# A change to a kernel

A Trainium2 kernel in raw Bass. Each change is traced through the code before it is run; then its result is given, and at the end why.

## The inputs

From the reference program:

~~~python
kernel_name = 'mk_adj_ffn_d2_adj_r2_9bbc05'
~~~

The reference program's inputs, by name, type and shape:

~~~text
x: float32 [4096, 128]
adj: float32 [4096, 4096]
L0_gnn_W: float32 [128, 128]
L0_ffn_W_fx: float32 [512, 128]
L0_ffn_b_fx: float32 [512]
L0_ffn_W_x: float32 [512, 128]
L0_ffn_b_x: float32 [512]
L0_ffn_W_slice: float32 [64, 64]
L0_ffn_b_slice: float32 [64]
L0_ffn_temperature: float32 [1, 8, 1, 1]
L0_ffn_hy_in_w: float32 [1168, 512]
L0_ffn_hy_conv_w: float32 [640, 3]
L0_ffn_hy_conv_b: float32 [640]
L0_ffn_hy_dt_bias: float32 [8]
L0_ffn_hy_A_log: float32 [8]
L0_ffn_hy_D: float32 [8]
L0_ffn_hy_fcD_w: float32 [8, 512]
L0_ffn_hy_norm_w: float32 [512]
L0_ffn_hy_out_w: float32 [512, 512]
L0_ffn_out_w: float32 [128, 512]
L0_ffn_out_b: float32 [128]
L1_gnn_h0: float32 [4096, 128]
L1_gnn_a: float32 [256, 1]
L1_gnn_temp: float32 [5]
L1_ffn_route_id: int32 [64]
L1_ffn_Wi: float32 [256, 128]
L1_ffn_bi: float32 [256]
L1_ffn_Wr: float32 [2, 16, 256, 256]
L1_ffn_br: float32 [2, 16, 256]
L1_ffn_Ws: float32 [2, 1, 256, 256]
L1_ffn_bs: float32 [2, 1, 256]
L1_ffn_Wo: float32 [128, 256]
L1_ffn_bo: float32 [128]
~~~

## The kernel

This version passes the check below. Parts that the changes do not touch are left out, as marked.

~~~python
from contextlib import ExitStack
import numpy as np
import concourse.bass as bass
from concourse import mybir
# ... lines 5 to 10 stand in the diff
AX = mybir.AxisListType
RMAX = bass.bass_isa.ReduceOp.max
P = 128
N = 4096
F = 128
NT = N // P
BANK = 512
NB = N // BANK
HALF = N // 2
EPS = 1e-5
H = 8
G = 64
HG = H * G
DI = 512
NS = 64
NPROJ = 2 * DI + 2 * NS + 2 * H
CH = 6
NE = 16
HID = 256
KH = HID // P
# ... lines 31 to 36 stand in the diff
    def __call__(self, ins):
        self.n += 1
        ins.then_inc(self.sem, 1)
        self.eng.wait_ge(self.sem, self.turn + self.n)
    def enter(self, i, per):
        self.start, self.per, self.turn = self.n, per, i * per
    def leave(self, turns):
        assert self.n - self.start == self.per, (self.n - self.start, self.per)
        self.n, self.turn = self.start + self.per * turns, 0
class Core:
    def __init__(self, nc, args, out):
        self.nc, self.args, self.out = nc, args, out
    def stage(self, name):
        return Stage(self, name)
class Stage:
    def __init__(self, core, name):
        self.core, self.nc, self.name, self.ctx = core, core.nc, name, ExitStack()
# ... lines 54 to 57 left out
    def sb(self, name, shape, dt=F32):
        return self.ctx.enter_context(self.nc.sbuf_tensor(f"{self.name}_{name}", shape, dt))
    def ps(self, name, shape, dt=F32):
        return self.ctx.enter_context(self.nc.psum_tensor(f"{self.name}_{name}", shape, dt))
    def sem(self, name):
        return self.core.ctx.enter_context(self.nc.semaphore(f"{self.name}_{name}"))
# ... lines 64 to 71 left out
def column(ap, t):
    return ap[:, bass.ds(t, 1), :].rearrange("p a f -> p (a f)")
def token_statistics(nc, dve, own, stats, mean, var_eps, x=None):
# ... lines 75 to 86 left out
    nc.vector.tensor_scalar(mean[:, :], mean[:, :], 0.5, None, ALU.mult)
    own(nc.vector.scalar_tensor_tensor(out=m2_o, in0=mean_o, scalar=F / 4, in1=mean_o, op0=ALU.mult, op1=ALU.mult))
    own(nc.vector.tensor_tensor(m2_e, m2_e, m2_o, ALU.add))
    own(nc.vector.tensor_scalar(var_eps[:, :], m2_e, 1.0 / F, EPS, ALU.mult, ALU.add))
# ... lines 91 to 110 stand in the diff
    own(nc.vector.tensor_copy(parts[1], rest))
    own(nc.vector.tensor_tensor(rest, rest, parts[1], ALU.subtract))
    own(nc.vector.tensor_copy(parts[2], rest))
class SliceWeights:
    def __init__(self, core, st):
        self.core = core
        words = core.mask[:, NT - 4:NT, :].rearrange("p t n -> p (t n)").bitcast(F32)
        at = 0
# ... lines 119 to 130 left out
        self.rest = take(1, width)
        self.parts = take(1, 3 * width // 2).bitcast(BF16).rearrange("p (k n) -> p k n", k=3)
# ... lines 133 to 145 left out
    def move(self, queue):
        queue.wait_ge(self.split, 1)
        for k in range(3):
            queue.dma_start(self.core.bias3[k:k + 1, :], self.parts[:, k, :]).then_inc(self.moved, 16)
        queue.wait_ge(self.moved, 48)
    def multiply(self, pe):
        nc, acc = self.core.nc, self.core.acc
# ... lines 153 to 158 left out
    def finish(self, dve, own):
        core, nc, acc, row = self.core, self.core.nc, self.core.acc, self.row
# ... lines 161 to 173 left out
def gcn_propagate(core, st):
# ... lines 175 to 178 left out
    cols = st.sb("cols", [P, 4, HALF])
    slices = SliceWeights(core, st)
    made = st.sem("made")
# ... lines 182 to 189 left out
    scale = st.sb("scale", [P, 2])
# ... lines 191 to 194 left out
    cols_masked = st.sem("cols_masked")
# ... lines 196 to 199 left out
    dve_own = st.sem("dve_own")
    pe_own = st.sem("pe_own")
    with st.block() as block:
        @block.gpsimd
        def _(pool):
            constants(core, pool, made)
            slices.move(pool)
        @block.sync
        def _(sp):
            sp.dma_start(core.x[:, :, :], natural(core.args["x"])).then_inc(x_in, 16)
            slices.load(sp)
            with sp.Fori(0, NT // 2) as i:
                for b in range(2):
# ... lines 213 to 216 left out
                    for h in range(2):
                        sp.wait_ge(cols_masked, 2 * t + h + 1)
                        sp.wait_ge(cols_used, 2 * t + h + 1)
                        sp.dma_start(cols[:, 2 * b + h, :], adj_cols[t, h]).then_inc(cols_in[2 * b + h], 16)
        @block.scalar
        def _(act):
            act.sem_inc(rows_summed, 2)
            with act.Fori(0, NT // 2) as i:
                for b in range(2):
                    t = 2 * i + b
                    for h in range(2):
                        act.wait_ge(rows_in[h], 16 * (t + 1))
                        nc.scalar.activation(rows[:, h, :], rows[:, h, :], ACT.Copy,
                                             accum_out=half_sum[:, b, h:h + 1]).then_inc(rows_summed, 1)
                    act.wait_ge(var_ready, t + 1)
                    nc.scalar.activation(root[:, b:b + 1], var_sum[:, b:b + 1], ACT.Sqrt).then_inc(root_ready, 1)
        @block.vector
        def _(dve):
            own = Chain(dve, dve_own)
            dve.sem_inc(cols_masked, 4)
# ... lines 237 to 243 left out
            with dve.Fori(0, NT // 2) as i:
                own.enter(i, 4)
                for b in range(2):
# ... lines 247 to 253 left out
                    own(nc.vector.reciprocal(scale[:, b:b + 1], root[:, b:b + 1]))
                    dve.wait_ge(cols_used, 2 * t + 2)
                    nc.vector.tensor_scalar(y[:, b, :], column(core.x, t), mean[:, bass.ds(t, 1)],
                                            scale[:, b:b + 1], ALU.subtract, ALU.mult).then_inc(y_ready, 1)
# ... lines 258 to 264 stand in the diff
            acc = core.acc
            pe.sem_inc(cols_used, 4)
            slices.multiply(pe)
            pe.wait_ge(slices.read, 1)
# ... lines 269 to 285 left out
def gcn_finish(core, st):
# ... lines 287 to 300 left out
    with st.block() as block:
        @block.sync
        def _(sp):
            sp.dma_start(w[:, :], core.args["L0_gnn_W"]).then_inc(w_in, 16)
        @block.scalar
        def _(act):
            nc.scalar.activation(d_root[:, :], core.rowsum[:, :], ACT.Sqrt).then_inc(rooted, 1)
            def evacuate(k, b):
                act.wait_ge(projected, k + 1)
                nc.scalar.activation(evac[:, b, :], core.acc[:, bass.ds(k, 1), :].rearrange("p a f -> p (a f)"),
                                     ACT.Copy).then_inc(evacuated, 1)
            def scale(k, b):
# ... lines 313 to 356 left out
def slice_gather(core, st):
# ... lines 358 to 368 left out
    inv = st.sb("inv", [P, 2, 2 * H])
# ... lines 370 to 374 left out
    turned = st.sem("turned")
# ... lines 376 to 384 left out
    dve_own = st.sem("dve_own")
# ... lines 386 to 391 left out
    def steps(eng, step, own=None, per=0):
# ... lines 393 to 481 left out
            def turn(u, m):
                pe.wait_ge(normed, u + 1)
                for q in range(2):
                    ins = nc.tensor.transpose(xnT_ps[:, m % 2, q, :], xn[:, m, q, 0:F], core.ident[:, :])
                ins.then_inc(turned, 1)
# ... lines 487 to 557 left out
    inv = st.sb("inv", [P, 4])
# ... lines 559 to 589 left out
    dve_own = st.sem("dve_own")
    with st.block() as block:
        @block.sync
        def _(sp):
            sp.dma_start(hy_outT[:, :, :], a["L0_ffn_hy_out_wT"].rearrange("(k p) n -> p k n", p=P)).then_inc(loaded, 16)
        @block.gpsimd
        def _(pool):
            nc.gpsimd.memset(gt[:, :], 0.0)
            nc.gpsimd.memset(lt[:, :], 0.0).then_inc(masks, 1)
            pool.wait_ge(masks, 1)
            nc.gpsimd.affine_select(out=gt[:, :], in_=gt[:, :], compare_op=ALU.is_ge, fill=1.0,
                                    base=0, pattern=[[1, G]], channel_multiplier=-1)
            nc.gpsimd.affine_select(out=lt[:, :], in_=lt[:, :], compare_op=ALU.is_ge, fill=1.0,
                                    base=0, pattern=[[-1, G]], channel_multiplier=1).then_inc(masks, 1)
# ... lines 604 to 780 left out
def slice_scatter(core, st):
# ... lines 782 to 787 left out
    turned = st.sem("turned")
# ... lines 789 to 796 left out
    with st.block() as block:
        @block.sync
        def _(sp):
            with sp.Fori(0, turns) as i:
                for b in range(2):
                    g = 2 * i + b
                    sp.wait_ge(turned, 2 * g + 2)
                    for c in range(2):
                        sp.dma_start(sw[:, b, 2 * c:2 * c + 2, :].rearrange("p a f -> p (a f)"),
                                     core.sw_dram[bass.ds(2 * g + c, 1), :, :].rearrange("a p f -> p (a f)")).then_inc(sw_in[b], 16)
# ... lines 807 to 829 left out
        def _(act):
            act.sem_inc(swT_ready, 2)
            with act.Fori(0, turns) as i:
                for b in range(2):
                    g = 2 * i + b
                    act.wait_ge(scattered, g + 1)
                    for c in range(2):
                        act.wait_ge(turned, 2 * g + c + 5)
                        nc.scalar.activation(swT[:, 2 * c:2 * c + 2, :, :], swT_ps[:, 2 * c:2 * c + 2, :, :], ACT.Copy).then_inc(swT_ready, 1)
# ... lines 839 to 854 left out
        def _(pool):
            pool.wait_ge(sw_in[0], 32)
            pool.dma_start(core.x[:, :, :], natural(core.x_dram)).then_inc(x_back, 16)
            pool.wait_ge(x_back, 16)
            with pool.Fori(0, turns) as i:
                for b in range(2):
                    g = 2 * i + b
                    pool.wait_ge(added, g + 3)
                    pool.dma_start(x_groups[g], core.x[:, bass.ds(Q * g, Q), :]).then_inc(core.x_saved, 16)
def slice_attention(core):
    with core.stage("slice") as st:
        core.gathered = st.sb("gathered", [P, 4, F + 1])
        core.way_back = st.sb("way_back", [P, 4, F])
        core.mixer_weights = MixerWeights(st)
# ... lines 869 to 874 left out
def attention_factors(core, st):
# ... lines 876 to 882 left out
    xn = st.sb("xn", [P, 2, 4, F])
    xnT = st.sb("xnT", [P, 2, BANK])
    feats = st.sb("feats", [P, 2, NT])
# ... lines 886 to 894 stand in the diff
    loaded = st.sem("loaded")
    rooted = st.sem("rooted")
    stats_done = st.sem("stats_done")
# ... lines 898 to 900 left out
    turned = st.sem("turned")
# ... lines 902 to 908 left out
    dve_own = st.sem("dve_own")
    with st.block() as block:
        @block.sync
        def _(sp):
            sp.dma_start(a_cols[:, :], a["L1_gnn_a"]).then_inc(loaded, 16)
            sp.dma_start(core.coef[:, :], a["L1_gnn_temp"].partition_broadcast(P)).then_inc(loaded, 16)
        @block.gpsimd
        def _(pool):
            pool.wait_ge(top_ready, 1)
            nc.gpsimd.partition_all_reduce(top_all[:, :], top[:, :], P, RMAX).then_inc(top_ready, 1)
        @block.scalar
        def _(act):
            act.wait_ge(stats_done, 1)
            nc.scalar.activation(root[:, :], var_eps[:, :], ACT.Sqrt).then_inc(rooted, 1)
            act.wait_ge(core.x_saved, 16 * NB)
            with act.Fori(0, NB // 2) as i:
                for b in range(2):
                    act.wait_ge(turned, 2 * i + b + 1)
                    nc.scalar.activation(xnT[:, b, :], xnT_ps[:, b, :], ACT.Copy).then_inc(xnT_ready, 1)
                    nc.scalar.activation(core.x[:, bass.ds(8 * i + 4 * b, 4), :], xn[:, b, :, :], ACT.Copy).then_inc(written_back, 1)
            act.wait_ge(expo_ready, 1)
            nc.scalar.activation(expo[:, 0:3, :], expo[:, 0:3, :], ACT.Exp).then_inc(exped, 1)
            nc.scalar.activation(core.coef[:, :], core.coef[:, :], ACT.Exp, scale=-1.0).then_inc(exped, 1)
            act.wait_ge(expo_ready, 2)
            nc.scalar.activation(core.r_rows[:, :], core.r_rows[:, :], ACT.Exp, scale=SLOPE - 1.0).then_inc(exped, 1)
            act.wait_ge(exped, 3)
        @block.vector
        def _(dve):
# ... lines 937 to 951 left out
            def copy_rows(g, b):
                dve.wait_ge(rows_done, g + 1)
                nc.vector.tensor_copy(core.r_rows[:, bass.ds(g * BANK, BANK)], rows_ps[:, b, :]).then_inc(rows_copied, 1)
# ... lines 955 to 963 left out
            dve.wait_ge(written_back, NB + 2)
# ... lines 965 to 974 left out
            dve.wait_ge(rows_copied, NB + 2)
            own(nc.vector.tensor_scalar(core.r_rows[:, :], core.r_rows[:, :], top_all[:, :], 0.0, ALU.add, ALU.max))
            dve.sem_inc(expo_ready, 1)
            dve.wait_ge(exped, 2)
            high, low, r = (expo[:, k, :] for k in range(3))
            nc.vector.tensor_copy(core.r[:, :], r)
# ... lines 981 to 999 stand in the diff
            pe.sem_inc(rows_copied, 2)
            pe.wait_ge(loaded, 32)
            pe.wait_ge(a_ready, 1)
            def turn(g, b):
                pe.wait_ge(normed, g + 1)
                for q in range(4):
                    ins = nc.tensor.transpose(xnT_ps[:, b, q * P:(q + 1) * P], xn[:, b, q, :], core.ident[:, :])
                ins.then_inc(turned, 1)
# ... lines 1008 to 1014 left out
            with pe.Fori(0, NB // 2 - 1) as i:
                for b in range(2):
                    turn(2 * i + (b + 1), 1 - b)
                    products(2 * i + b, b)
            turn(NB - 1, 1)
# ... lines 1020 to 1216 stand in the diff
    coef, rest_of = core.coef, core.coef_rest
# ... lines 1218 to 1224 stand in the diff
    x_in = st.sem("x_in")
    h0_in = [st.sem(f"h0_in{b}") for b in range(2)]
    h0_used = st.sem("h0_used")
    dve_own = st.sem("dve_own")
    above_ready = st.sem("above_ready")
    weighed = st.sem("weighed")
    used = st.sem("used")
    picked = st.sem("picked")
    ended = st.sem("ended")
    acc = core.acc2
    NC = N // CHUNK
    with st.block() as block:
        @block.sync
        def _(sp):
            sp.dma_start(core.rest[:, :, :], natural(core.x_dram)).then_inc(x_in, 16)
            with sp.Fori(0, NT // 2) as i:
                for b in range(2):
                    j = 2 * i + b
                    sp.wait_ge(h0_used, j + 1)
                    sp.dma_start(h0[:, b, :], h0_tiles[j]).then_inc(h0_in[b], 16)
        @block.gpsimd
        def _(pool):
            with pool.Fori(0, NT // 2) as i:
                for b in range(2):
                    j = 2 * i + b
                    pool.wait_ge(used, NC * j + 1)
                    nc.gpsimd.tensor_copy(fj[:, b, :], column(core.x, j))
                    nc.gpsimd.tensor_copy(tokj[:, b, :], column(core.token, j)).then_inc(picked, 1)
        @block.scalar
        def _(act):
            with act.Fori(0, NT // 2) as i:
                for b in range(2):
                    j = 2 * i + b
                    act.wait_ge(picked, j + 1)
                    for c in range(NC):
                        act.wait_ge(weighed, NC * j + c + 1)
                        nc.scalar.activation(above[:, c % 2, :], core.r_rows[:, c * CHUNK:(c + 1) * CHUNK], ACT.Relu,
                                             scale=tokj[:, b, LOW:LOW + 1], bias=tokj[:, b, NEG_HIGH:NEG_HIGH + 1]).then_inc(above_ready, 1)
        @block.vector
        def _(dve):
# ... lines 1265 to 1274 left out
            with dve.Fori(0, NT // 2) as i:
                own.enter(i, 2)
                for b in range(2):
                    j = 2 * i + b
                    for c in range(NC):
# ... lines 1280 to 1285 left out
                        rest = column(core.rest, j)
# ... lines 1287 to 1297 left out
        def _(pe):
# ... lines 1299 to 1313 left out
            last.then_inc(ended, 1)
            pe.wait_ge(ended, 1)
def attention_finish(core, st):
# ... lines 1317 to 1319 left out
    turned = st.sem("turned")
    dve_own = st.sem("dve_own")
    acc = core.acc2
    with st.block() as block:
        @block.sync
        def _(sp):
            load_expert_weights(core, sp)
        @block.scalar
        def _(act):
            with act.Fori(0, NB // 2) as i:
                for b in range(2):
                    g = 2 * i + b
                    act.wait_ge(turned, g + 1)
                    nc.scalar.activation(evac[:, b, :], column(acc, g), ACT.Copy).then_inc(evacuated, 1)
        @block.tensor
        def _(pe):
            pe.sem_inc(turned, 2)
            for g in range(NB):
                pe.wait_ge(evacuated, g + 1)
                for q in range(4):
                    last = nc.tensor.transpose(acc[:, g, q * P:(q + 1) * P], evac[:, g % 2, q * P:(q + 1) * P], core.ident[:, :])
                last.then_inc(turned, 1)
        @block.vector
        def _(dve):
            own = Chain(dve, dve_own)
            with dve.Fori(0, NB // 2) as i:
                own.enter(i, 1)
                for b in range(2):
                    g = 2 * i + b
                    dve.wait_ge(turned, g + 3)
                    for q in range(4):
                        t = 4 * g + q
                        ins = nc.vector.scalar_tensor_tensor(
                            out=column(core.x, t), in0=acc[:, bass.ds(g, 1), q * P:(q + 1) * P].rearrange("p a f -> p (a f)"),
                            scalar=core.mu[:, bass.ds(t, 1)], in1=column(core.rest, t), op0=ALU.mult, op1=ALU.add)
                own(ins)
                for q in range(8):
                    nc.vector.bn_stats(core.stats[:, bass.ds(8 * i + q, 1), :], core.x[:, bass.ds(8 * i + q, 1), :])
                own.leave(NB // 2)
# ... lines 1359 to 1377 stand in the diff
            core.rest = outer.sb("rest", [P, NT, F])
            core.acc2 = outer.ps("acc2", [P, NB, BANK])
            with core.stage("att2p") as s:
# ... lines 1381 to 1385 left out
    core.x_saved = core.late.sem("x_saved")
    slice_attention(core)
    if upto > 3:
        core.route = core.late.sb("route", [1, N // TOK], I32)
        core.small_in = core.late.sem("small_in")
        core.weights_in = [core.late.sem(f"weights_in{l}") for l in range(2)]
        graph_attention(core)
TOK = N // 64
U = 4
WARM = 12
def expert_weights(core):
    words = core.mask[:, 0:24, :].rearrange("p t n -> p (t n)").bitcast(F32)
    size = KH * NE * (HID + 1)
    core.w_routed = words[:, 0:2 * size].rearrange("p (l k e h) -> p l k e h", l=2, k=KH, e=NE)
    at = 2 * size
    core.w_shared = words[:, at:at + 2 * KH * (HID + 1)].rearrange("p (l k h) -> p l k h", l=2, k=KH)
    at += 2 * KH * (HID + 1)
    core.w_in = words[:, at:at + HID]
    at += HID
    core.w_out = words[:, at:at + KH * F].rearrange("p (k f) -> p k f", k=KH)
    at += KH * F
    core.b_in = words[:, at:at + KH]
# ... lines 1408 to 1416 left out
def routed_mlp(core, st):
# ... lines 1418 to 1435 left out
    turned = st.sem("turned")
# ... lines 1437 to 1443 left out
    dve_own = st.sem("dve_own")
# ... lines 1445 to 1449 left out
    def sum_weights(eng, g, l, ahead):
# ... lines 1451 to 1453 left out
        for q in range(U):
            if ahead:
                eng.wait_ge(h_ready[l + 1], U * g - U + q + 1)
            for s in range(2):
                picked = core.w_routed[:, l, :, bass.ds(expert[2 * q + s], 1), :].rearrange("p k a h -> p k (a h)")
                ins = eng.tensor_tensor(w_sum[:, l, q, s, :, :], picked, core.w_shared[:, l, :, :], ALU.add)
            ins.then_inc(w_ready[l], 1)
    with st.block() as block:
        @block.gpsimd
        def _(pool):
            pool.wait_ge(w_shared_ready, 1)
            sum_weights(pool, 0, 1, False)
            with pool.Fori(0, groups - 1) as i:
                sum_weights(pool, i + 1, 1, True)
        @block.sync
        def _(sp):
            sp.sem_inc(stored, 16)
            with sp.Fori(0, groups) as i:
                sp.wait_ge(res_ready, i + 2)
                sp.dma_start(x_out[i], res[:, :, :]).then_inc(stored, 16)
            sp.wait_ge(stored, 16 * (groups + 1))
        @block.scalar
        def _(act):
# ... lines 1477 to 1479 left out
            def first(g):
                for c in range(PAIRS):
                    act.wait_ge(h_done[0], PAIRS * g + c + 1)
                    for k in range(KH):
                        ins = nc.scalar.activation(hT[0][:, 2 * c:2 * c + 2, k, :], first_ps[:, 2 * c:2 * c + 2, k, :], ACT.Relu,
                                                   bias=core.b_in[:, k:k + 1])
                    ins.then_inc(h_ready[0], 1)
            def layer(g, l):
                for q in range(U):
                    act.wait_ge(h_done[l + 1], U * g + q + 1)
                    for s in range(2):
                        for k in range(KH):
                            part = slice(s * TOK, (s + 1) * TOK)
                            ins = nc.scalar.activation(hT[l + 1][:, q, k, part], layer_ps[:, q, k, part], ACT.Relu,
                                                       bias=w_sum[:, l, q, s, k, HID:HID + 1])
# ... lines 1495 to 1508 left out
        def _(dve):
# ... lines 1510 to 1526 left out
            for l in range(2):
                for k in range(KH):
                    part = core.w_shared[:, l, k, k * P:(k + 1) * P]
# ... lines 1530 to 1542 left out
        def _(pe):
            mm, tr = nc.tensor.matmul, nc.tensor.transpose
            def turn(g):
                pe.wait_ge(normed, g + 1)
                for q in range(U):
                    ins = tr(turn_ps[:, q, :], xn[:, q, :], core.ident[:, :])
                ins.then_inc(turned, 1)
            def first(g):
# ... lines 1551 to 1556 left out
            def layer(g, l):
                for q in range(U):
                    pe.wait_ge(w_ready[l], U * g + q + 1)
                    pe.wait_ge(h_ready[l], U * g + q + 1 if l else PAIRS * g + q // 2 + 1)
                    for s in range(2):
                        part = slice(s * TOK, (s + 1) * TOK)
# ... lines 1563 to 1575 left out
            pe.sem_inc(turned, 1)
# ... lines 1577 to 1590 left out
def program(nc, args, out, upto=99):
    core = Core(nc, args, out)
    core.ctx = ExitStack()
    with core.ctx, core.stage("keep") as keep:
        core.ident = keep.sb("ident", [P, P])
        core.ones_b = keep.sb("ones_b", [P, P], BF16)
        core.zeros_b = keep.sb("zeros_b", [P, BANK], BF16)
        core.x = keep.sb("x", [P, NT, F])
        core.bias3 = keep.sb("bias3", [P, HG + 2 * F], BF16)
        core.wc = keep.sb("wc", [P, HG])
# ... lines 1601 to 1607 stand in the diff
        core.half_u2 = keep.sb("half_u2", [P, NT])
        core.mu = keep.sb("mu", [P, NT])
        core.stats = keep.sb("stats", [P, NT, 6])
        with core.stage("masked") as masked:
            core.mask = masked.sb("mask", [P, NT, N], U8)
            with core.stage("gcn") as st:
                core.acc = st.ps("acc", [P, NB, BANK])
# ... lines 1615 to 1632 left out
            def _(sp):
                sp.dma_start(natural(core.out), core.x[:, :, :]).then_inc(stored, 16)
                sp.wait_ge(stored, 16)
# ... lines 1636 to 1693 left out
~~~

## The check

Each version is built for the chip and then run in the instruction-level simulator with its race detector on. The run must end, and the outputs must be finite and agree with the reference within bounds. A version can fail by a data race, a semaphore race, a deadlock, NaN or inf, wrong values, a read of memory that it has not written, or a refusal by the build. The simulator fills memory that was never written with NaN and refuses most reads of bytes that still belong to an earlier tile.

## Change 1, to the kernel above

~~~diff
--- before.py
+++ after.py
@@ -5,6 +5,7 @@
 F32 = mybir.dt.float32
 BF16 = mybir.dt.bfloat16
 U8 = mybir.dt.uint8
+F8 = mybir.dt.float8e4
 I32 = mybir.dt.int32
 ALU = mybir.AluOpType
 ACT = mybir.ActivationFunctionType
@@ -31,6 +32,8 @@
 THRESH = 1e-6
 SLOPE = 0.2
 A_LOG_CAP = 69.0
+MARK = 64.0
+MARK_F8 = 2.0
 class Chain:
     def __init__(self, eng, sem):
         self.eng, self.sem, self.n, self.turn, self.start = eng, sem, 0, 0, 0
@@ -91,20 +94,10 @@
 def constants(core, pool, made):
     nc = core.nc
     nc.gpsimd.memset(core.ident[:, :], 0.0).then_inc(made, 1)
-    nc.gpsimd.memset(core.select[:, :, :], 0.0).then_inc(made, 1)
-    pool.wait_ge(made, 2)
+    pool.wait_ge(made, 1)
     nc.gpsimd.affine_select(out=core.ident[:, :], in_=core.ident[:, :], compare_op=ALU.not_equal,
                             fill=1.0, base=0, pattern=[[-1, P]], channel_multiplier=1).then_inc(made, 1)
-    for g in range(4):
-        part = core.select[32 * g:32 * g + 32, g // 2, :]
-        nc.gpsimd.memset(part, 1.0).then_inc(made, 1)
-        pool.wait_ge(made, 3 * g + 4)
-        nc.gpsimd.affine_select(out=part, in_=part, compare_op=ALU.is_ge,
-                                fill=0.0, base=0, pattern=[[-3, 4]], channel_multiplier=1).then_inc(made, 1)
-        pool.wait_ge(made, 3 * g + 5)
-        nc.gpsimd.affine_select(out=part, in_=part, compare_op=ALU.is_ge,
-                                fill=0.0, base=2, pattern=[[3, 4]], channel_multiplier=-1).then_inc(made, 1)
-    pool.wait_ge(made, 15)
+    pool.wait_ge(made, 2)
 def split3(nc, own, parts, src, rest):
     own(nc.vector.tensor_copy(parts[0], src))
     own(nc.vector.tensor_tensor(rest, src, parts[0], ALU.subtract))
@@ -258,7 +251,7 @@
                     for h in range(2):
                         dve.wait_ge(cols_in[2 * b + h], 16 * (i + 1))
                         nc.vector.tensor_scalar(core.mask[:, bass.ds(t, 1), h * HALF:(h + 1) * HALF].rearrange("p a f -> p (a f)"),
-                                                cols[:, 2 * b + h, :], 0.0, None, ALU.is_gt).then_inc(cols_masked, 1)
+                                                cols[:, 2 * b + h, :], 0.0, MARK, ALU.is_gt, ALU.mult).then_inc(cols_masked, 1)
                 own.leave(NT // 2)
         @block.tensor
         def _(pe):
@@ -886,9 +879,9 @@
     top = st.sb("top", [P, 1])
     top_all = st.sb("top_all", [P, 1])
     expo = st.sb("expo", [P, 3, NT])
-    fours = st.sb("fours", [P, 4, NT])
-    parts = st.sb("parts", [P, 3, 4, NT], BF16)
-    rest = st.sb("rest", [P, 4, NT])
+    squares = st.sb("squares", [P, 2, NT])
+    parts = st.sb("parts", [P, 3, 2, NT], BF16)
+    rest = st.sb("rest", [P, 2, NT])
     xnT_ps = st.ps("xnT_ps", [P, 2, BANK])
     rows_ps = st.ps("rows_ps", [P, 2, BANK])
     feats_ps = st.ps("feats_ps", [P, BANK])
@@ -981,19 +974,19 @@
             nc.vector.tensor_copy(core.token[:, :, HIGH], high)
             nc.vector.tensor_copy(core.token[:, :, LOW], low)
             nc.vector.tensor_scalar(core.token[:, :, NEG_HIGH], high, -1.0, None, ALU.mult)
+            nc.vector.tensor_scalar(core.token[:, :, MARK_HIGH], high, MARK, None, ALU.mult)
+            nc.vector.tensor_copy(core.x0[:, :], core.x[:, :, 0])
             own(nc.vector.tensor_scalar(core.coef[:, :], core.coef[:, :], 1.0, None, ALU.add))
             own(nc.vector.reciprocal(core.coef[:, :], core.coef[:, :]))
             nc.vector.tensor_scalar(core.coef_rest[:, :], core.coef[:, :], -1.0, 1.0, ALU.mult, ALU.add)
-            nc.vector.tensor_copy(fours[:, 0, :], high)
-            nc.vector.tensor_tensor(fours[:, 1, :], high, high, ALU.mult)
-            nc.vector.tensor_copy(fours[:, 2, :], low)
-            nc.vector.tensor_tensor(fours[:, 3, :], low, low, ALU.mult)
-            own(nc.vector.memset(core.weigh[:, :, :], 0.0))
-            split3(nc, own, [parts[:, k, :, :] for k in range(3)], fours[:, :, :], rest[:, :, :])
+            nc.vector.memset(core.x[:, :, 0:1], 1.0)
+            nc.vector.scalar_tensor_tensor(out=squares[:, 0, :], in0=high, scalar=1.0 / MARK_F8, in1=high, op0=ALU.mult, op1=ALU.mult)
+            own(nc.vector.scalar_tensor_tensor(out=squares[:, 1, :], in0=low, scalar=1.0 / MARK_F8, in1=low, op0=ALU.mult, op1=ALU.mult))
+            split3(nc, own, [parts[:, k, :, :] for k in range(3)], squares[:, :, :], rest[:, :, :])
             for k in range(3):
-                nc.vector.tensor_copy(core.weigh[:, :, k:6:3].rearrange("p t q -> p q t"), parts[:, k, 0:2, :])
-                nc.vector.tensor_scalar(core.weigh[:, :, WK + k:WK + 6:3].rearrange("p t q -> p q t"), parts[:, k, 0:2, :], -1.0, None, ALU.mult)
-                ins = nc.vector.tensor_copy(core.weigh[:, :, WK + 6 + k:WK + 12:3].rearrange("p t q -> p q t"), parts[:, k, 2:4, :])
+                nc.vector.tensor_copy(core.weigh[:, :, k], parts[:, k, 0, :])
+                nc.vector.tensor_scalar(core.weigh[:, :, 3 + k], parts[:, k, 0, :], -1.0, None, ALU.mult)
+                ins = nc.vector.tensor_copy(core.weigh[:, :, 6 + k], parts[:, k, 1, :])
             own(ins)
         @block.tensor
         def _(pe):
@@ -1020,197 +1013,187 @@
             products(NB - 2, 0)
             products(NB - 1, 1)
             nc.tensor.matmul(feats_ps[:, P:2 * P], core.zeros_b[:, 0:P], core.zeros_b[:, 0:P], start=True, stop=True).then_inc(feats_done, 1)
-WK = 12
 CHUNK = 1024
-HIGH, LOW, NEG_HIGH = range(3)
-def propagate_first(core, st, half):
+HIGH, LOW, NEG_HIGH, MARK_HIGH = range(4)
+RING = 3
+ACC_BANKS = ((0, 1, 2, 3), (6, 7, 0, 1))
+SUM_BANKS = ((4, 5), (2, 3))
+WEIGHTS = (slice(0, 3), slice(3, 9))
+def turn_sums(core, kept, half):
+    for q in range(8):
+        ins = core.nc.tensor.transpose(core.psum[:, SUM_BANKS[half][q // 4], (q % 4) * P:(q % 4 + 1) * P],
+                                       kept[:, q * P:(q + 1) * P], core.ident[:, :])
+    return ins
+def add_sums(core, half):
     nc = core.nc
-    above = st.sb("above", [P, 2, CHUNK])
-    mask_b = st.sb("mask_b", [P, 2, CHUNK], BF16)
-    z = st.sb("z", [P, 2, CHUNK])
-    lower = st.sb("lower", [P, 2, CHUNK], BF16)
-    tokj = st.sb("tokj", [P, 2, 3])
-    xj = st.sb("xj", [P, 2, F])
-    wj = st.sb("wj", [P, 2, 2 * WK], BF16)
+    lo = SUM_BANKS[half][0]
+    for k in range(2):
+        v = core.psum[:, lo:lo + 2, :].rearrange("p c (u g w) -> p c u g w", u=4, g=4)[:, :, :, 2 * k:2 * k + 2, :]
+        tiles = core.two[:, :, half * 16:half * 16 + 16].rearrange("p s (c k u) -> p s c k u", c=2, k=2)[:, :, :, k, :]
+        for c in range(2):
+            nc.vector.tensor_reduce(tiles[:, 0, c, :], v[:, c, :, :, 0:3], AX.XY, ALU.add)
+            ins = nc.vector.tensor_reduce(tiles[:, 1, c, :], v[:, c, :, 1, 3:6], AX.X, ALU.add)
+    return ins
+def propagate_first(core, st):
+    nc = core.nc
+    z = st.sb("z", [P, RING, HALF])
+    lower = st.sb("lower", [P, 2 * HALF], U8)
+    sums_kept = lower[:, :].bitcast(F32)
     above_ready = st.sem("above_ready")
-    sign_ready = st.sem("sign_ready")
-    mask_ready = st.sem("mask_ready")
     z_ready = st.sem("z_ready")
+    z_used = st.sem("z_used")
     lower_ready = st.sem("lower_ready")
-    used = st.sem("used")
-    picked = st.sem("picked")
-    ended = st.sem("ended")
-    kept = st.sem("kept")
-    acc, sums = core.acc, core.sums
-    base = half * HALF
+    sums_used = st.sem("sums_used")
+    acc_copied = st.sem("acc_copied")
+    sums_copied = st.sem("sums_copied")
+    turned = st.sem("turned")
+    dve_own = st.sem("dve_own")
+    units = 2 * NT
     with st.block() as block:
-        @block.gpsimd
-        def _(pool):
-            with pool.Fori(0, NT // 2) as i:
-                for b in range(2):
-                    j = 2 * i + b
-                    pool.wait_ge(used, 2 * j + 2)
-                    nc.gpsimd.tensor_copy(xj[:, b, :], column(core.x, j))
-                    nc.gpsimd.tensor_copy(tokj[:, b, :], column(core.token, j))
-                    nc.gpsimd.tensor_copy(wj[:, b, :], column(core.weigh, j)).then_inc(picked, 1)
         @block.scalar
         def _(act):
-            with act.Fori(0, NT // 2) as i:
-                for b in range(2):
-                    j = 2 * i + b
-                    act.wait_ge(picked, j + 1)
-                    for c in range(2):
-                        n = 2 * j + c
-                        lo = base + c * CHUNK
-                        act.wait_ge(z_ready, n + 1)
-                        nc.scalar.activation(above[:, c, :], core.r_rows[:, lo:lo + CHUNK], ACT.Relu,
-                                             scale=tokj[:, b, LOW:LOW + 1], bias=tokj[:, b, NEG_HIGH:NEG_HIGH + 1]).then_inc(above_ready, 1)
-                        act.wait_ge(above_ready, n + 1)
-                        act.wait_ge(used, n + 3)
-                        nc.scalar.activation(lower[:, c, :], above[:, c, :], ACT.Sign).then_inc(sign_ready, 1)
-            if half == 0:
-                act.wait_ge(ended, 1)
-                nc.scalar.activation(core.acc_kept[:, :], acc[:, :, :].rearrange("p k c -> p (k c)"), ACT.Copy).then_inc(kept, 1)
-                act.wait_ge(kept, 2)
+            for n in range(units):
+                half, j = divmod(n, NT)
+                if n == NT + RING - 1:
+                    act.wait_ge(z_used, NT)
+                    for k in range(4):
+                        nc.scalar.activation(core.acc_kept[:, k * BANK:(k + 1) * BANK], core.psum[:, ACC_BANKS[0][k], :],
+                                             ACT.Copy).then_inc(acc_copied, 1)
+                if n >= RING:
+                    act.wait_ge(z_used, n - RING + 1)
+                    act.wait_ge(lower_ready, n - RING + 1)
+                nc.scalar.activation(z[:, n % RING, :], core.r_rows[:, half * HALF:(half + 1) * HALF], ACT.Relu,
+                                     scale=core.token[:, j, LOW:LOW + 1], bias=core.token[:, j, NEG_HIGH:NEG_HIGH + 1]).then_inc(above_ready, 1)
+            act.wait_ge(acc_copied, 4)
         @block.vector
         def _(dve):
-            dve.sem_inc(z_ready, 2)
-            dve.sem_inc(lower_ready, 2)
-            with dve.Fori(0, NT // 2) as i:
-                for b in range(2):
-                    j = 2 * i + b
-                    for c in range(2):
-                        n = 2 * j + c
-                        lo = base + c * CHUNK
-                        dve.wait_ge(used, n + 3)
-                        nc.vector.tensor_copy(mask_b[:, c, :], column(core.mask[:, :, lo:lo + CHUNK], j)).then_inc(mask_ready, 1)
-                        dve.wait_ge(above_ready, n + 1)
-                        nc.vector.scalar_tensor_tensor(out=z[:, c, :], in0=above[:, c, :], scalar=tokj[:, b, HIGH:HIGH + 1],
-                                                       in1=column(core.mask[:, :, lo:lo + CHUNK], j), op0=ALU.add, op1=ALU.mult).then_inc(z_ready, 1)
-                        dve.wait_ge(sign_ready, n + 1)
-                        dve.wait_ge(mask_ready, n + 1)
-                        nc.vector.tensor_tensor(lower[:, c, :], lower[:, c, :], mask_b[:, c, :], ALU.mult).then_inc(lower_ready, 1)
-            if half == 0:
-                dve.wait_ge(ended, 1)
-                nc.vector.tensor_copy(core.sums_kept[:, :, :], sums[:, :, :]).then_inc(kept, 1)
-                dve.wait_ge(kept, 2)
+            own = Chain(dve, dve_own)
+            for n in range(units):
+                half, j = divmod(n, NT)
+                dve.wait_ge(above_ready, n + 1)
+                zn = z[:, n % RING, :]
+                nc.vector.scalar_tensor_tensor(out=zn, in0=zn, scalar=core.token[:, j, HIGH:HIGH + 1],
+                                               in1=core.mask[:, j, half * HALF:(half + 1) * HALF], op0=ALU.add, op1=ALU.mult).then_inc(z_ready, 1)
+                if n == NT:
+                    dve.wait_ge(sums_used, NT)
+                    nc.vector.tensor_copy(sums_kept, core.psum[:, SUM_BANKS[0][0]:SUM_BANKS[0][0] + 2, :].rearrange("p c n -> p (c n)")).then_inc(sums_copied, 1)
+                    dve.wait_ge(turned, 1)
+                elif n >= 2:
+                    dve.wait_ge(sums_used, n - 1)
+                dve.wait_ge(z_ready, n + 1)
+                nc.vector.tensor_scalar(lower[:, n % 2 * HALF:(n % 2 + 1) * HALF], zn, core.token[:, j, MARK_HIGH:MARK_HIGH + 1], MARK,
+                                        ALU.is_gt, ALU.mult).then_inc(lower_ready, 1)
+                if n == NT:
+                    own(add_sums(core, 0))
         @block.tensor
         def _(pe):
-            pe.sem_inc(used, 4)
-            for k in range(4):
-                nc.tensor.matmul(acc[:, k, :], core.zeros_b[:, 0:P], core.zeros_b[:, :], start=True, stop=False)
-            for c in range(2):
-                nc.tensor.matmul(sums[:, c, :], core.zeros_b[:, 0:P], core.zeros_b[:, :], start=True, stop=False)
-            if half == 1:
-                turn_sums(core, core.sums_kept, 0)
-            with pe.Fori(0, NT // 2) as i:
-                for b in range(2):
-                    j = 2 * i + b
-                    pe.wait_ge(picked, j + 1)
+            for n in range(units):
+                half, j = divmod(n, NT)
+                pe.wait_ge(z_ready, n + 1)
+                for k in range(4):
+                    if n == NT and k >= 2:
+                        pe.wait_ge(acc_copied, k - 1)
+                    last = nc.tensor.matmul(core.psum[:, ACC_BANKS[half][k], :], core.x[:, j, :], z[:, n % RING, k * BANK:(k + 1) * BANK],
+                                            start=j == 0, stop=j == NT - 1)
+                last.then_inc(z_used, 1)
+                if j == 0:
+                    if half == 1:
+                        pe.wait_ge(sums_copied, 1)
+                        turn_sums(core, sums_kept, 0).then_inc(turned, 1)
+                        pe.wait_ge(acc_copied, 4)
                     for c in range(2):
-                        n = 2 * j + c
-                        pe.wait_ge(z_ready, n + 3)
-                        for k in range(2):
-                            nc.tensor.matmul(acc[:, 2 * c + k, :], xj[:, b, :], z[:, c, k * BANK:(k + 1) * BANK],
-                                             start=False, stop=False)
-                        pe.wait_ge(lower_ready, n + 3)
-                        for k in range(2):
-                            for m, moving in enumerate((mask_b, lower)):
-                                at = 32 * (2 * k + m)
-                                last = nc.tensor.matmul(sums[at:at + WK, c, :], wj[:, b, m * WK:(m + 1) * WK],
-                                                        moving[:, c, k * BANK:(k + 1) * BANK], start=False, stop=False)
-                        last.then_inc(used, 1)
-            for k in range(4):
-                nc.tensor.matmul(acc[:, k, :], core.zeros_b[:, 0:P], core.zeros_b[:, :], start=False, stop=True)
-            for c in range(2):
-                last = nc.tensor.matmul(sums[:, c, :], core.zeros_b[:, 0:P], core.zeros_b[:, :], start=False, stop=True)
-            last.then_inc(ended, 1)
-            pe.wait_ge(ended, 1)
-def turn_sums(core, kept, half):
-    nc = core.nc
-    for u in range(NT // 2):
-        t = NT // 2 * half + u
-        ins = nc.tensor.matmul(core.psum[:, NB - 1, 4 * t:4 * t + 4], kept[:, u // 8, (u % 4) * P:(u % 4 + 1) * P],
-                               core.select[:, (u // 4) % 2, :], start=True, stop=True)
-    return ins
+                        nc.tensor.matmul(core.psum[:, SUM_BANKS[half][c], :], core.zeros_b[:, 0:P], core.zeros_b[:, :], start=True, stop=False)
+                pe.wait_ge(lower_ready, n + 1)
+                for k in range(4):
+                    lo = k * BANK
+                    for m, byte in enumerate((core.mask[:, j, half * HALF + lo:half * HALF + lo + BANK],
+                                              lower[:, n % 2 * HALF + lo:n % 2 * HALF + lo + BANK])):
+                        w = core.weigh[:, j, WEIGHTS[m]]
+                        at = 32 * (2 * (k % 2) + m)
+                        last = nc.tensor.matmul(core.psum[at:at + w.shape[1], SUM_BANKS[half][k // 2], :], w, byte.bitcast(F8),
+                                                start=False, stop=j == NT - 1)
+                last.then_inc(sums_used, 1)
+            pe.wait_ge(sums_used, units)
+UNIT_BANKS = (4, 6, 0, 4)
 def features(core, st):
     nc = core.nc
-    acc, sums = core.acc, core.sums
-    turned_ps = core.psum
     acc_kept = [core.acc_kept, st.sb("acc_kept", [P, HALF])]
-    sums_kept = st.sb("sums_kept", [P, 2, BANK])
-    four = st.sb("four", [P, NT, 4])
-    tok = st.sb("tok", [P, 3, NT])
-    clamped = st.sb("clamped", [P, HALF])
+    sums_kept = st.sb("sums_kept", [P, 2 * BANK])
+    squares = st.sb("squares", [P, NT])
+    share = st.sb("share", [P, NT])
+    first = st.sb("first", [P, NT])
+    clamped = st.sb("clamped", [P, 8, F])
     acc_copied = st.sem("acc_copied")
     sums_copied = st.sem("sums_copied")
-    four_done = st.sem("four_done")
-    four_copied = st.sem("four_copied")
+    sums_turned = st.sem("sums_turned")
     turned = st.sem("turned")
     share_ready = st.sem("share_ready")
     x_scaled = st.sem("x_scaled")
+    unit_read = st.sem("unit_read")
     dve_own = st.sem("dve_own")
-    four_ps = turned_ps[:, NB - 1, 0:4 * NT]
     with st.block() as block:
         @block.tensor
         def _(pe):
+            def turn(u):
+                for q in range(8):
+                    t = 8 * u + q
+                    ins = nc.tensor.transpose(core.psum[:, UNIT_BANKS[u] + q // 4, (q % 4) * P:(q % 4 + 1) * P],
+                                              acc_kept[t // 16][:, (t % 16) * P:(t % 16 + 1) * P], core.ident[:, :])
+                ins.then_inc(turned, 1)
+            turn(0)
             pe.wait_ge(sums_copied, 1)
-            turn_sums(core, sums_kept, 1).then_inc(four_done, 1)
-            for g in range(NB):
-                if g == NB // 2 - 1:
-                    pe.wait_ge(four_copied, 1)
-                if g == NB // 2:
-                    pe.wait_ge(acc_copied, 1)
-                for q in range(4):
-                    t = 4 * g + q
-                    last = nc.tensor.transpose(turned_ps[:, (g + NB // 2) % NB, q * P:(q + 1) * P],
-                                               acc_kept[g // 4][:, (t % 16) * P:(t % 16 + 1) * P], core.ident[:, :])
-                last.then_inc(turned, 1)
+            turn_sums(core, sums_kept, 1).then_inc(sums_turned, 1)
+            pe.wait_ge(acc_copied, 1)
+            turn(1)
+            pe.wait_ge(acc_copied, 2)
+            turn(2)
+            pe.wait_ge(unit_read, 1)
+            turn(3)
         @block.scalar
         def _(act):
-            nc.scalar.activation(acc_kept[1][:, :], acc[:, :, :].rearrange("p k c -> p (k c)"), ACT.Copy).then_inc(acc_copied, 1)
-            act.wait_ge(share_ready, 1)
-            with act.Fori(0, NB) as g:
-                for q in range(4):
-                    t = 4 * g + q
-                    last = nc.scalar.activation(column(core.x, t), column(core.x, t), ACT.Copy, scale=tok[:, 2, bass.ds(t, 1)])
+            for k in range(2):
+                bank = ACC_BANKS[1][2 * k]
+                nc.scalar.activation(acc_kept[1][:, k * CHUNK:(k + 1) * CHUNK], core.psum[:, bank:bank + 2, :].rearrange("p c n -> p (c n)"),
+                                     ACT.Copy).then_inc(acc_copied, 1)
+            for u in range(4):
+                act.wait_ge(share_ready, u + 1)
+                for t in range(8 * u, 8 * u + 8):
+                    last = nc.scalar.activation(core.x[:, t, :], core.x[:, t, :], ACT.Copy, scale=share[:, t:t + 1])
                 last.then_inc(x_scaled, 1)
         @block.vector
         def _(dve):
             own = Chain(dve, dve_own)
-            r, inv, rowsum = core.r[:, :], core.inv_z[:, :], core.half_u2[:, :]
-            nc.vector.tensor_copy(sums_kept[:, :, :], sums[:, :, :]).then_inc(sums_copied, 1)
-            dve.wait_ge(four_done, 1)
-            own(nc.vector.tensor_copy(four[:, :, :].rearrange("p t k -> p (t k)"), four_ps))
-            dve.sem_inc(four_copied, 1)
-            nc.vector.tensor_tensor(tok[:, 0, :], four[:, :, 2], r, ALU.mult)
-            own(nc.vector.tensor_tensor(tok[:, 1, :], four[:, :, 3], r, ALU.mult))
-            nc.vector.tensor_tensor(tok[:, 0, :], tok[:, 0, :], four[:, :, 0], ALU.add)
-            own(nc.vector.tensor_tensor(tok[:, 1, :], tok[:, 1, :], r, ALU.mult))
-            nc.vector.reciprocal(inv, tok[:, 0, :])
-            own(nc.vector.tensor_tensor(tok[:, 1, :], tok[:, 1, :], four[:, :, 1], ALU.add))
-            own(nc.vector.tensor_tensor(tok[:, 1, :], tok[:, 1, :], inv, ALU.mult))
-            own(nc.vector.scalar_tensor_tensor(out=rowsum, in0=tok[:, 1, :], scalar=0.5, in1=inv, op0=ALU.mult, op1=ALU.mult))
-            own(nc.vector.tensor_scalar(tok[:, 2, :], rowsum, -1.0, core.coef_rest[:, 2:3], ALU.mult, ALU.add))
-            dve.sem_inc(share_ready, 1)
-            for half in range(2):
-                with dve.Fori(0, NB // 4) as i:
-                    own.enter(i, 1)
-                    for b in range(2):
-                        g = NB // 2 * half + 2 * i + b
-                        bank = 2 * i + (b + NB // 2 * (1 - half))
-                        dve.wait_ge(turned, g + 1)
-                        dve.wait_ge(x_scaled, g + 1)
-                        for q in range(4):
-                            t = 4 * g + q
-                            ins = nc.vector.scalar_tensor_tensor(
-                                out=column(core.x, t), in0=turned_ps[:, bass.ds(bank, 1), q * P:(q + 1) * P].rearrange("p a f -> p (a f)"),
-                                scalar=inv[:, bass.ds(t, 1)], in1=column(core.x, t), op0=ALU.mult, op1=ALU.add)
-                    own(ins)
-                    own.leave(NB // 4)
-                v = core.x[:, half * (NT // 2):(half + 1) * (NT // 2), :].rearrange("p q f -> p (q f)")
-                own(nc.vector.tensor_scalar(clamped[:, :], v, THRESH, -THRESH, ALU.min, ALU.max))
-                own(nc.vector.tensor_tensor(v, v, clamped[:, :], ALU.subtract))
+            inv, rowsum = core.inv_z, core.half_u2
+            lo = SUM_BANKS[1][0]
+            nc.vector.tensor_copy(sums_kept[:, :], core.psum[:, lo:lo + 2, :].rearrange("p c n -> p (c n)")).then_inc(sums_copied, 1)
+            nc.vector.tensor_copy(core.x[:, :, 0], core.x0[:, :])
+            own(nc.vector.tensor_tensor(core.r[:, :], core.r[:, :], core.r[:, :], ALU.mult))
+            dve.wait_ge(sums_turned, 1)
+            own(add_sums(core, 1))
+            own(nc.vector.tensor_tensor(squares[:, :], core.two[:, 1, :], core.r[:, :], ALU.mult))
+            own(nc.vector.tensor_tensor(squares[:, :], squares[:, :], core.two[:, 0, :], ALU.add))
+            for u in range(4):
+                tiles = slice(8 * u, 8 * u + 8)
+                v = core.psum[:, UNIT_BANKS[u]:UNIT_BANKS[u] + 2, :].rearrange("p c (q f) -> p (c q) f", q=4)
+                dve.wait_ge(turned, u + 1)
+                own(nc.vector.reciprocal(inv[:, tiles], v[:, :, 0]))
+                own(nc.vector.scalar_tensor_tensor(out=rowsum[:, tiles], in0=squares[:, tiles], scalar=0.5 * MARK * MARK, in1=inv[:, tiles],
+                                                   op0=ALU.mult, op1=ALU.mult))
+                own(nc.vector.tensor_tensor(rowsum[:, tiles], rowsum[:, tiles], inv[:, tiles], ALU.mult))
+                own(nc.vector.tensor_scalar(share[:, tiles], rowsum[:, tiles], -1.0, core.coef_rest[:, 2:3], ALU.mult, ALU.add))
+                dve.sem_inc(share_ready, 1)
+                own(nc.vector.tensor_reduce(first[:, tiles], v[:, :, 1:F], AX.X, ALU.add))
+                own(nc.vector.tensor_tensor(first[:, tiles], first[:, tiles], inv[:, tiles], ALU.mult))
+                dve.wait_ge(x_scaled, u + 1)
+                nc.vector.tensor_tensor(core.x[:, tiles, 0], core.x[:, tiles, 0], first[:, tiles], ALU.subtract)
+                for q in range(8):
+                    t = 8 * u + q
+                    ins = nc.vector.scalar_tensor_tensor(out=core.x[:, t, 1:F], in0=v[:, q, 1:F], scalar=inv[:, t:t + 1],
+                                                         in1=core.x[:, t, 1:F], op0=ALU.mult, op1=ALU.add)
+                own(ins)
+                dve.sem_inc(unit_read, 1)
+                own(nc.vector.tensor_scalar(clamped[:, :, :], core.x[:, tiles, :], THRESH, -THRESH, ALU.min, ALU.max))
+                own(nc.vector.tensor_tensor(core.x[:, tiles, :], core.x[:, tiles, :], clamped[:, :, :], ALU.subtract))
 def propagate_second(core, st):
     nc = core.nc
     h0_tiles = core.args["L1_gnn_h0"].rearrange("(t p) f -> t p f", p=P)
@@ -1218,7 +1201,7 @@
     above = st.sb("above", [P, 2, CHUNK])
     z = st.sb("z", [P, 2, CHUNK])
     fj = st.sb("fj", [P, 2, F])
-    tokj = st.sb("tokj", [P, 2, 3])
+    tokj = st.sb("tokj", [P, 2, 4])
     h0 = st.sb("h0", [P, 2, F])
     k0 = st.sb("k0", [P, 2])
     gamma = st.sb("gamma", [P, NT])
@@ -1359,19 +1342,18 @@
 def graph_attention(core):
     with core.stage("attn") as st:
         core.r_rows = st.sb("r_rows", [P, N])
-        core.weigh = st.sb("weigh", [P, NT, 2 * WK], BF16)
-        core.token = st.sb("token", [P, NT, 3])
+        core.weigh = st.sb("weigh", [P, NT, 9], BF16)
+        core.token = st.sb("token", [P, NT, 4])
+        core.x0 = st.sb("x0", [P, NT])
+        core.two = st.sb("two", [P, 2, NT])
         core.r = st.sb("r", [P, NT])
         with core.stage("attf") as s:
             attention_factors(core, s)
         with core.stage("att1") as outer:
             core.acc_kept = outer.sb("acc_kept", [P, HALF])
-            core.sums_kept = outer.sb("sums_kept", [P, 2, BANK])
             core.psum = outer.ps("psum", [P, NB, BANK])
-            core.acc, core.sums = core.psum[:, 0:4, :], core.psum[:, 4:6, :]
-            for half in range(2):
-                with core.stage(f"att1p{half}") as s:
-                    propagate_first(core, s, half)
+            with core.stage("att1p") as s:
+                propagate_first(core, s)
             with core.stage("att1f") as s:
                 features(core, s)
         with core.stage("att2") as outer:
@@ -1601,7 +1583,6 @@
         core.sw_dram = nc.dram_tensor("sw_scratch", (NT // 2, P, 2 * HG), F32, kind="Internal").ap()
         core.x_dram = nc.dram_tensor("x_scratch", (N, F), F32, kind="Internal").ap()
         core.rowsum = keep.sb("rowsum", [P, NT])
-        core.select = keep.sb("select", [P, 2, 4])
         core.coef = keep.sb("coef", [P, 5])
         core.coef_rest = keep.sb("coef_rest", [P, 5])
         core.inv_z = keep.sb("inv_z", [P, NT])
~~~

### Trace

1. Hunks in order.
- F8 alias, MARK = 64.0, MARK_F8 = 2.0.
- `constants`: `select` is removed, and `made` now ends at 2.
- GCN mask bytes become 0 or 64.
- `attention_factors`: `squares`, `parts` and `rest` have two rows; there is a `token` MARK_HIGH column, `x0`, column 0 of `core.x` set to 1, and a nine-column `weigh`.
- `propagate_first`: one unrolled stage of 64 units; z ring of 3; `lower` as U8 with an F32 view; acc banks (0-3), then (6,7,0,1); sum banks (4,5), then (2,3); new semaphores.
- `features`: four units in banks 4, 6, 0, 4; feature 0 is rebuilt.
- `propagate_second`: `tokj` has width 4.
- Allocation edits; `select` is dropped.

2. `made`: the memset gives 1 and the affine_select gives 2. The printed final wait is 2. Other waits on `made` would be in lines left out, so nothing is concluded from them. Removing `select` is matched by its only printed reader, the old `turn_sums`, going away.

3. Mask value. `(cols > 0.0) * 64` into U8 gives byte 0x40. As float8e4 with bias 7 that is exponent 8, mantissa 0, so 2.0. As a DVE operand it converts to 64. `squares` holds high²/2 and low²/2, so byte times weight gives high² and low². Both scales agree.

4. `attention_factors`. The DVE waits `written_back` at NB + 2 before this code, so ACT's writes to `core.x` have landed when `x0` is copied. Does `memset(core.x[:, :, 0:1])` overtake that read? Two `own(...)` waits stand between them on the strict FIFO engine. PE reads `xn` and `xnT` here, not `core.x`. `weigh` columns 0-2 are high parts, 3-5 negated high parts and 6-8 low parts, so all nine are written. The parts come after `split3`'s owned operations. The last copy is owned, so earlier in-order copies have finished too.

5. Ring, first trips. At n=0,1,2 ACT writes slots 0,1,2 without a wait. At n=3 it waits for `z_used` 1 and `lower_ready` 1, so unit 0 has been read by both PE and DVE. The DVE waits for `above_ready` n+1, updates z in place, then waits for `z_ready` n+1 before reading it for `lower`, which closes the same-engine read-after-write. At n=2 it waits for `sums_used` 1, so slot 0 of `lower` is free. A middle trip, n=17: ACT needs 15 of each, meaning unit 14 is done, and 14 % 3 = 17 % 3 = 2.

6. Half change at n=32. ACT issues n=32 and 33 needing `z_used` 30 and 31. At n=34 it waits for `z_used` 32 and copies banks 0-3. PE at n=32 writes banks 6 and 7, then waits for `acc_copied` 1 for bank 0 and 2 for bank 1. Each overwrite follows its own bank's copy. The copies need only unit 31's matmuls, so there is no cycle through unit 32.

7. Same point, sums. The DVE waits for `sums_used` 32 and copies banks 4 and 5 into `sums_kept`. That is 1024 fp32 = 4096 bytes, exactly `lower`. PE has finished reading both slots by then. PE waits for `sums_copied`, transposes into banks 4 and 5, increments `turned`, waits for `acc_copied` 4 and clears banks 2 and 3. The DVE waits for `turned` before writing `lower` slot 0. At n=33 it waits for `sums_used` 32, and `turned` already covers slot 1. `add_sums(core, 0)` reads banks 4 and 5, where PE does nothing more in this stage. At n=63 ACT needs 61 of each; the last waits are `acc_copied` 4 and `sums_used` 64. No deadlock appears.

8. PSUM accumulation bits. Acc banks start with start=True at j=0, over all 128 partitions and the whole bank. Sum banks are opened by a zero matmul over all partitions, and later writes at 0, 32, 64 and 96 use start=False. The Trainium skill's PSUM page says start bits clear per bank and quadrant, and no second start falls inside either group. Unwritten rows stay zero, so the transposes see no NaN.

9. `add_sums` indices. Chunk k sits in bank k//2, at groups 2(k%2)+m. Transposed column block q holds c=q//4, u=q%4, and the tile is 8c + 4k + u, matching `(c k u)`. Row 0 sums groups m=0,1 over 0:3: mask·high² minus lower·high². Row 1 takes m=1 over 3:6, the low² part. This is the intended sum.

10. Is `lower` the right indicator? z = 64(relu(low·r−high)+high) where masked, compared with 64·high. Multiplication by 64 is exact, and unmasked z is 0, below a positive threshold. If `above` vanishes in rounding, both branches give nearly the same square.

11. `features` order. turn(0) writes banks 4 and 5, whose last reader finished with the owned `add_sums`. `turn_sums` writes banks 2 and 3 after `sums_copied`. turn(1) writes 6 and 7 after `acc_copied` 1; turn(2) writes 0 and 1 after 2. turn(3) reuses 4 and 5 after `unit_read` 1, issued after unit 0's last PSUM read was owned. No two engines meet in a bank. Units 2 and 3 read `acc_kept[1]` columns 0-1023 and 1024-2047, both copied.

12. `features` arithmetic. Column 0 of the stationary is 1, so transposed element 0 is 64Z and `inv` = 1/(64Z). `0.5 * MARK * MARK` times inv² gives 0.5·sum/Z², as before. `core.r` is squared and owned before use. Feature 0 is the negated sum of the other 127, valid because the normalised tokens sum to zero; `core.x` receives `xn` directly. The lines that make `xn` are left out. `x0` is restored before `share_ready`, so ACT scales the true value.

13. `propagate_second` now has mask 64 with `inv_z` carrying 1/64. They cancel if the hidden gamma and mu lines use `inv_z` once; those lines are left out. A later reader of `core.r` is also unseen, and none is printed.

14. Space in bytes during att1p. mask 131072, x 16384, r_rows 16384, z 24576, lower 4096, acc_kept 8192: 200704. weigh 576, token 512, x0 128, two 256, r 128: 202304. ident 512, ones 256, zeros 1024, bias3 1536, wc 2048: 207680. Small keeps about 1350 and route 256: about 209290, against about 212800. The replaced version held about 39.5 KB in stage, outer and `weigh`; this one holds about 37.4 KB, plus 0.5 KB of token, x0 and two. It shrinks.

15. Operand legality. The fp8 moving operand against a bf16 stationary avoids fp32 mixing; the Trainium skill does not say whether the two may differ. Outputs start at 0/32/64/96. PSUM writes are fp32. DVE operations with a PSUM input have only one such input.

16. Weighing. No printed line shows a fault. The riskiest new access is the reuse of `lower` as `sums_kept`, closed by `dve.wait_ge(turned, 1)`. Leftover risk lies in mixed operand types and the unseen uses of `made` and `inv_z`. The forecast is a pass.

Verdict before the run: it passes the check (chance of passing: 82 in 100).

### Result

The version passed the check. It also gave the right result on a Trainium2 chip.

## Why change 1 passed

A near version failed with a data race:

~~~text
PsumBankConflict: PSUM bank conflict (core 0): DVE READ(att1_psum) and the earlier PE WRITE(att1_psum) both use PSUM bank 4, partitions 0-31, and nothing orders them: the earlier instruction is PE instruction #1388 and engine DVE is only synchronized with PE instructions through #1387.
Prior Instruction I-3791 :  PE Matmult out=[dt.float32@att1_psum_set+2048:[[4096, 128], [1, 512]]] in=[dt.bfloat16@keep_zeros_b_set:[[512, 128], [1, 512]], dt.bfloat16@keep_zeros_b_set:[[512, 128], [1, 128]]] start_tensor_calc=False stop_tensor_calc=True tile_size=(128, 128) tile_position=(0, 0) 
[cut]
~~~

From that version to this one:

~~~diff
--- before.py
+++ after.py
@@ -1112,11 +1112,7 @@
                         at = 32 * (2 * (k % 2) + m)
                         last = nc.tensor.matmul(core.psum[at:at + w.shape[1], SUM_BANKS[half][k // 2], :], w, byte.bitcast(F8),
-                                                start=False, stop=False)
+                                                start=False, stop=j == NT - 1)
                 last.then_inc(sums_used, 1)
-                if j == NT - 1:
-                    for c in range(2):
-                        last = nc.tensor.matmul(core.psum[:, SUM_BANKS[half][c], :], core.zeros_b[:, 0:P], core.zeros_b[:, :], start=False, stop=True)
-            last.then_inc(turned, 1)
-            pe.wait_ge(turned, 2)
+            pe.wait_ge(sums_used, units)
 UNIT_BANKS = (4, 6, 0, 4)
 def features(core, st):
~~~

The place most easily broken is the DVE's read of banks 4 and 5 at n = 32. It copies them into `sums_kept` after `dve.wait_ge(sums_used, NT)`. That count is complete only when unit 31's last sums matmul completes. In this version that matmul also carries `stop=j == NT - 1`, and no later PE write reaches bank 4 or 5 until `pe.wait_ge(sums_copied, 1)`, after which `turn_sums` writes them.

The near version issued closing zero matmuls over both sum banks after `last.then_inc(sums_used, 1)`. The message names such a write: bank 4, `stop_tensor_calc=True`, operand `keep_zeros_b`, PE instruction #1388, with DVE synchronized only through #1387. The DVE read is not named; likely it is the copy into `sums_kept`.

The deciding rule has two sources. The message shows that a wait covers PE work only up to the incrementing instruction. The Trainium skill's PSUM page says two engines on one bank and quadrant at once collide. Its TensorE page says matmuls complete in program order, so one increment on the last is enough. The older kernel also closed with zero matmuls, but put `ended` on the last one and made the DVE wait for it. The near version on a chip: not run.

The trace in hindsight. The forecast was right. Step 7 decided it: `sums_used` 32 before the copy, `sums_copied` before PE writes banks 4 and 5 again. It did not say that the increment sits on the last write to those banks, nor look at the stop flag, and step 16 ranked the reuse of `lower` above this edge. Steps 2, 12 and 13 left open lines that are not printed: other waits on `made`, the making of `xn`, and the uses of `inv_z`. The pass and the right chip result settle those for this input, as well as step 15's doubt about a bf16 stationary with an fp8 moving operand.

To carry over. When a change moves or drops the matmul that closes an accumulation group, check that what the reader waits on covers the last PE write to that bank, closing matmuls of zeros included: an increment on that write or on a later matmul does.
